# A change to a kernel

A Trainium2 kernel in raw Bass. Each change is traced through the code before it is run; then its result is given, and at the end why.

## The inputs

The reference program's inputs, by name, type and shape:

~~~text
x: float32 [8, 128, 512]
itok_B_0_7: int32 [8]
itok_B_2_6: int32 [8]
itok_B_0_23: int32 [8]
itok_Bx16_0_63: int32 [8, 16]
itok_B_207_1644: int32 [8]
L0_cond_W: float32 [512, 512]
L0_cond_Wr: float32 [8, 512]
L0_cond_A: float32 [8, 16, 512]
L0_cond_B: float32 [8, 512, 16]
L1_cond_W_gate: float32 [1376, 512]
L1_cond_W_up: float32 [1376, 512]
L1_cond_W_down: float32 [512, 1376]
L1_cond_A_gate: float32 [1, 16, 16, 512]
L1_cond_B_gate: float32 [1, 16, 1376, 16]
L1_cond_A_up: float32 [1, 16, 16, 512]
L1_cond_B_up: float32 [1, 16, 1376, 16]
L1_cond_A_down: float32 [1, 16, 16, 1376]
L1_cond_B_down: float32 [1, 16, 512, 16]
L2_cond_W: float32 [512, 512]
L2_cond_b: float32 [512]
L2_cond_lora_As: float32 [32, 512, 16]
L2_cond_lora_Bs: float32 [32, 16, 512]
L3_cond_Wq: float32 [4096, 512]
L3_cond_Wk: float32 [1024, 512]
L3_cond_Wv: float32 [1024, 512]
L3_cond_Wo: float32 [512, 4096]
L3_cond_q_norm_w: float32 [128]
L3_cond_k_norm_w: float32 [128]
L3_cond_k_cache: float32 [64, 32, 8, 128]
L3_cond_v_cache: float32 [64, 32, 8, 128]
~~~

## The kernel

This version passes the check below. Parts that the changes do not touch are left out, as marked.

~~~python
import concourse.bass as bass
from concourse import mybir
from contextlib import ExitStack
import numpy as np
P = 128
NB, T, D = 8, 128, 512
NT = NB * T
C = D // P
HALF = 512
E, R = 8, 16
F = 1376
FC = (F + P - 1) // P
FR = F - (FC - 1) * P
FG = F // R
HQ, HK, DH = 32, 8, 128
REP = HQ // HK
PAGES, PSIZE, NPP = 64, 32, 16
L = NPP * PSIZE
KC = L // P
KEYS = L + T
NGP = HK // 2
UNITS = 2 * NB
EPS = 1e-6
SCALE = 1.0 / float(np.sqrt(DH))
NEG = -1e30
TWO_PI = 2.0 * np.pi
ROUND = 1.5 * 2.0 ** 23
# ... lines 28 to 30 left out
K_ID, K_BM, K_IO, K_E, K_FR, K_P, K_END = 0, 128, 136, 648, 656, 720, 721
# ... lines 32 to 41 left out
ALU = mybir.AluOpType
ACT = mybir.ActivationFunctionType
AX = mybir.AxisListType
def build(nc, a, out):
    with ExitStack() as ctx:
        def sb(name, shape, dt=fp32):
            return ctx.enter_context(nc.sbuf_tensor(name, shape, dt))
# ... lines 49 to 52 left out
        ident_r = sb("ident_r", [P, P], fp32r)
        x_scratch = nc.dram_tensor("x_scratch", (NB, P, 2, C, T), fp32, kind="Internal").ap()
        tab_scratch = nc.dram_tensor("tab_scratch", (NB, P, 4, DH), fp32, kind="Internal").ap()
        banks = ctx.enter_context(nc.psum_tensor("banks", [P, 8, 512], fp32))
        with ExitStack() as early:
            def early_sb(name, shape):
                return early.enter_context(nc.sbuf_tensor(name, shape, fp32))
# ... lines 60 to 65 left out
def layers012(nc, a, const, xT_b, acc, ints, q_w, k_w, banks):
    ident = const[:, K_ID:K_BM]
    blockmask = const[:, K_BM:K_IO]
    def bank(n):
        return banks[:, n, :]
    with ExitStack() as part1:
        ctx = part1
        def sb(name, shape, dt=fp32, stack=ctx):
            return stack.enter_context(nc.sbuf_tensor(name, shape, dt))
        def sem(name):
            return ctx.enter_context(nc.semaphore(name))
        xT_a = acc[:, :, :].rearrange("p b d -> p (b d)").rearrange("p (c t) -> p c t", c=C)
        RAW = 8
# ... lines 79 to 130 left out
        def rows(src, n, m=P):
            return src[n * P:n * P + m, :]
        def blockwise(dst, n, m=P):
            return dst[:, :, n * P:n * P + m]
# ... lines 135 to 154 left out
        def fr(n):
            return P if n < FC - 1 else FR
# ... lines 157 to 209 left out
        AD_TAIL = [g for g, (k, n) in enumerate(groups) if k == "ad" and 4 * n + 4 > FC - 1][0]
        GATHERED = 16 * (6 * NB + 2 * NB)
        block = ctx.enter_context(nc.Block())
        @block.sync
        def _(sp):
            sp.dma_start(const[:, :], a["shape_constants"]).then_inc(consts_in, 16)
            for k, g in sorted(ring_groups.items()):
                if k >= RAW:
                    prev = ring_groups[k - RAW]
                    sp.wait_ge(tr_filled[prev % 2], prev // 2 + 1)
                dst, src = load_of(g)
                sp.dma_start(dst, src).then_inc(raw_in[k % RAW], 16)
# ... lines 222 to 232 left out
                def row(name):
                    return a[name][0][bass.ds(k, 1)].rearrange("o r d -> (o r) d")
# ... lines 235 to 273 left out
            def all_copied(g):
                pe.wait_ge(tr_evac[0], (g + 1) // 2)
                pe.wait_ge(tr_evac[1], g // 2)
# ... lines 277 to 356 left out
        def _(act):
            for g in range(0, END0, 2):
                copy_out(act, g)
            act.wait_ge(router_d, 1)
            nc.scalar.activation(rt[:, 0, :, 1], rt[:, 0, :, 0], ACT.Exp).then_inc(router_exp, 1)
            act.wait_ge(gateT_filled, 1)
            nc.scalar.mul(xT_b[:, 0, 0:HALF], bank(5), 2.0)
            nc.scalar.mul(xT_b[:, 0, HALF:], bank(6), 2.0).then_inc(gateT_evac, 1)
            for g in range(END0 + END0 % 2, END1, 2):
                copy_out(act, g)
            for n in range(2 * FC):
                m = fr(n % FC)
                act.wait_ge(gu_filled, n + 1)
                if n >= 2:
                    act.wait_ge(gu_evac, n - 1)
                nc.scalar.activation(silu[0:m, n % 2, :], bank(2 + 2 * (n % 2))[0:m, :], ACT.Silu).then_inc(silu_done, 1)
# ... lines 373 to 384 left out
            def per_tile(col):
                return col.to_broadcast([P, NB, E])
# ... lines 387 to 414 left out
            def block_of(x, k):
                return x[:, k % C, (k // C % 2) * HALF:(k // C % 2 + 1) * HALF]
            def residual(k, dst, src):
                dve.wait_ge(lin_filled, k + 1)
                nc.vector.tensor_tensor(block_of(dst, k), bank(6 + k % 2), block_of(src, k), ALU.add).then_inc(lin_evac, 1)
# ... lines 420 to 457 left out
def attention_setup(nc, const, xT, ints, q_w, k_w, banks, acc, lens, ident_r, x_scratch, tab_scratch):
    ident = const[:, K_ID:K_BM]
    def bank(n):
        return banks[:, n, :]
    with ExitStack() as ctx:
        def sb(name, shape, dt=fp32):
            return ctx.enter_context(nc.sbuf_tensor(name, shape, dt))
        def sem(name):
            return ctx.enter_context(nc.semaphore(name))
# ... lines 467 to 476 left out
        def _(sp):
            sp.wait_ge(split_ready, 1)
            for b in range(NB):
                sp.dma_start(x_scratch[b], xs[:, :, :, b * T:(b + 1) * T].bitcast(fp32)).then_inc(stored, 16)
            sp.wait_ge(tabs_ready, 2)
            sp.dma_start(tab_scratch.rearrange("b p k d -> p b k d"), tabs[:, :, :, :]).then_inc(stored, 16)
            sp.wait_ge(stored, 16 * (NB + 1))
        @block.tensor
        def _(pe):
            for t in range(NB):
                for c in range(C):
                    last = pe.transpose(bank(t)[:, c * P:(c + 1) * P], xT[:, c, t * T:(t + 1) * T], ident)
                last.then_inc(x_filled, 1)
        @block.scalar
        def _(act):
            nc.scalar.copy(xs[:, 0, :, :], xT[:, :, :]).then_inc(hi_ready, 1)
            act.wait_ge(ang_ready, 1)
            nc.scalar.activation(ang[:, 0:2, :], ang[:, 0:2, :], ACT.Sin).then_inc(sin_ready, 1)
            for t in range(NB):
                act.wait_ge(x_filled, t + 1)
                nc.scalar.copy(acc[:, t, :], bank(t)).then_inc(x_evac, 1)
# ... lines 498 to 500 left out
            def link(ins):
                n[0] += 1
                ins.then_inc(step, 1)
                dve.wait_ge(step, n[0])
# ... lines 505 to 528 left out
            def rows_of(x, lo):
                return x[:, lo:lo + h].rearrange("p (o i) -> p o i", o=1).to_broadcast([P, NB, h])
# ... lines 531 to 536 left out
def attention(nc, a, out, const, banks, acc, lens, ident_r, x_scratch, tab_scratch):
    ident = const[:, K_ID:K_BM]
    key_index = const[:, K_IO:K_E]
    def bank(n):
        return banks[:, n, :]
    QP, OUT, SNEW = bank(0), bank(2), bank(5)
    flat01 = banks[:, 0:2, :].rearrange("p n c -> p (n c)")
    QK5 = flat01[:, 0:5 * DH].rearrange("p (h d) -> p h d", h=5)
    KV = bank(1)[:, 0:2 * DH]
    VN = bank(1)[:, DH:2 * DH]
    KTN = bank(1)[:, 2 * DH:4 * DH].rearrange("p (k t) -> p k t", k=2)
    KTC = bank(6)
    QTH, QTL = bank(7), bank(0)
    P_HI, P_LO = (bank(6), bank(0)), (bank(7), bank(1))
    with ExitStack() as ctx:
        def sb(name, shape, dt=fp32):
            return ctx.enter_context(nc.sbuf_tensor(name, shape, dt))
        RING = 4
# ... lines 555 to 560 left out
        tab = sb("tab", [P, 4, DH])
# ... lines 562 to 564 left out
        mask = sb("mask", [P, L])
        unused = sb("unused", [P, REP])
        ss = sb("ss", [P, 3, 5])
        idle = sb("idle", [P, 1])
        half_power = sb("half_power", [P, 5])
        qn = sb("qn", [P, 5, DH])
        rope_a = sb("rope_a", [P, 5, DH])
        rope_b = sb("rope_b", [P, 5, DH])
        sq = rope_b
        qr = sb("qr", [P, 2, 5, DH], fp32r)
        qT = [sb(f"qT{s}", [P, 2, REP, T], fp32r) for s in range(2)]
        kT = [sb(f"kT{s}", [P, 2, KEYS], fp32r) for s in range(2)]
        v_new = [sb(f"v_new{s}", [P, DH]) for s in range(2)]
        v = [sb(f"v{s}", [P, 2, KC + 1, DH], fp32r) for s in range(2)]
        probs = sb("probs", [P, REP, KEYS])
        p_hi = sb("p_hi", [P, REP, KEYS], fp32r)
        p_lo = sb("p_lo", [P, REP, KEYS], fp32r)
        stat = sb("stat", [P, 3, REP])
        sums = sb("sums", [P, 4, REP])
        pT = [sb(f"pT{s}", [P, 2, REP * T], fp32r) for s in range(2)]
        oT = sb("oT", [P, 2, REP * T], fp32r)
        count = {}
        def sem(name, n=0):
            s = ctx.enter_context(nc.semaphore(name))
            if n:
                count[s.name] = n
            return s
# ... lines 592 to 597 left out
        squared = sem("squared", 1)
        summed, ms_ready = sem("summed", 1), sem("ms_ready", 1)
        inv_rms = sem("inv_rms", 1)
        qn_ready = sem("qn_ready", 1)
        crossed = sem("crossed", 1)
        rotated, qr_hi = sem("rotated", 1), sem("qr_hi", 1)
        roped = sem("roped", 1)
        v_hi, v_ready = sem("v_hi", 1), sem("v_ready", 1)
        ktc_filled, ktc_hi, ktc_evac = sem("ktc_filled", 1), sem("ktc_hi", 1), sem("ktc_evac", 1)
        qt_filled, qt_evac = sem("qt_filled", 1), sem("qt_evac", 1)
        snew_filled = sem("snew_filled", 1)
        s_filled = sem("s_filled", REP)
        newmax = sem("newmax", 2)
        masked = sem("masked", REP)
        exp_done = sem("exp_done", REP)
        total, inverse = sem("total", 1), sem("inverse", 1)
        p_hi_ready, p_split = sem("p_hi_ready", REP), sem("p_split", REP)
        pt_filled = sem("pt_filled", KC + 1)
        p_hi_evac, p_lo_evac = sem("p_hi_evac", KC + 1), sem("p_lo_evac", KC + 1)
        pv_done = sem("pv_done", KC + 1)
        o_hi, o_ready = sem("o_hi", 1), sem("o_ready", 1)
        out_filled, out_evac = sem("out_filled", 1), sem("out_evac", 1)
        def wait(eng, s, u, n=None):
            k = count[s.name]
            eng.wait_ge(s, (u + 2) * k + (k if n is None else n))
        def before_first(eng, sems):
            for s in sems:
                eng.sem_inc(s, 2 * count[s.name])
        def row_count(u, n):
            return (u + 2) * (n // 2)
        def loops(eng, prepare, front, unit, tail):
            with eng.Fori(0, NGP) as g:
                prepare(g)
                u0 = g * UNITS
                front(u0, 0)
                unit(u0, 0, 0, False, True)
                with eng.Fori(0, NB - 1) as b:
                    u = u0 + 2 * b
                    unit(u + 1, 1, b, True, True)
                    unit(u + 2, 0, b + 1, True, True)
                unit(u0 + UNITS - 1, 1, NB - 1, True, False)
                tail(u0 + UNITS - 1, 1, NB - 1)
        def pt_slot_free(eng, u, c):
            if c < 2:
                wait(eng, pv_done, u - 1)
            else:
                wait(eng, pv_done, u, c - 1)
        def flat(x):
            return x.rearrange("p h t -> p (h t)")
        block = ctx.enter_context(nc.Block())
        @block.sync
        def _(sp):
            sp.dma_start(pages[:, :], a["itok_Bx16_0_63"].rearrange("(o b) n -> o (b n)", o=1)).then_inc(pages_in, 16)
            sp.wait_ge(pages_in, 16)
            wq = a["L3_cond_Wq"].rearrange("(g n p) d -> g n p d", g=NGP, p=P)
            wk = a["L3_cond_Wk"].rearrange("(g n p) d -> g n p d", g=NGP, p=P)
            wv = a["L3_cond_Wv"].rearrange("(g n p) d -> g n p d", g=NGP, p=P)
            wo = a["L3_cond_Wo"].rearrange("(o p) (g j k) -> g o j p k", p=P, g=NGP, j=2)
            cache = {"k": a["L3_cond_k_cache"], "v": a["L3_cond_v_cache"]}
            with sp.Fori(0, NGP) as g:
                for n in range(20):
                    if n < 8:
                        src = wq[bass.ds(g, 1), n]
                    elif n < 12:
                        src = (wk if n < 10 else wv)[bass.ds(g, 1), n % 2]
                    else:
                        src = wo[bass.ds(g, 1), (n - 12) // 2, n % 2]
                    sp.wait_ge(wt_filled, g * 20 + n + 1)
                    sp.dma_start(w_raw[:, n % RING, :], src.rearrange("o p d -> (o p) d")).then_inc(w_in[n % RING], 16)
                with sp.Fori(0, NB) as b:
                    u = g * UNITS + 2 * b
                    row_pages = [sp.value_load(pages[0:1, bass.ds(b * NPP + n, 1)], min_val=0, max_val=PAGES - 1) for n in range(NPP)]
                    def gather(dst, kind, s):
                        for n in range(NPP):
                            sp.dma_start(dst[PSIZE * (n % 4):PSIZE * (n % 4 + 1), n // 4, :, :],
                                         cache[kind][bass.ds(row_pages[n], 1), :, bass.ds(2 * g, 2), :].rearrange("o s h d -> (o s) h d")).then_inc(s, 16)
                    wait(sp, proj_filled, u - 1)
                    sp.dma_start(xb[:, :, :, :].bitcast(fp32), x_scratch[bass.ds(b, 1)].rearrange("o p k c t -> (o p) k c t")).then_inc(row_in, 16)
                    wait(sp, qr_hi, u - 1)
                    sp.dma_start(tab[:, :, :], tab_scratch[bass.ds(b, 1)].rearrange("o p k d -> (o p) k d")).then_inc(row_in, 16)
                    wait(sp, ktc_filled, u - 1)
                    gather(k_raw, "k", k_in)
                    wait(sp, masked, u - 1)
                    sp.dma_start(len_b[:, :], lens[:, bass.ds(b, 1)]).then_inc(len_in, 16)
                    wait(sp, v_ready, u - 1)
                    gather(v_raw, "v", v_in)
            wait(sp, out_evac, NGP * UNITS - 1)
            sp.dma_start(out.rearrange("b t d -> t b d"), acc[:, :, :]).then_inc(out_stored, 16)
            sp.wait_ge(out_stored, 16)
        @block.tensor
        def _(pe):
            before_first(pe, [proj_filled, ktc_filled, qt_filled, snew_filled, s_filled, pt_filled, pv_done, out_filled])
            pe.sem_inc(wt_filled, RING)
            def product(dst, w, x, start, stop):
                pe.matmul(dst, w[0], x[0], start=start, stop=False)
                pe.matmul(dst, w[0], x[1], start=False, stop=False)
                return pe.matmul(dst, w[1], x[0], start=False, stop=stop)
            def halves(x, *at):
                return x[(slice(None), 0) + at], x[(slice(None), 1) + at]
            def turn(dst, src, identity=ident_r[:, :]):
                return pe.transpose(dst.bitcast(fp32r), src, identity)
            def prepare(g):
                for n in range(20):
                    pe.wait_ge(w_in[n % RING], (g * 5 + n // RING + 1) * 16)
                    if n < 2:
                        wait(pe, (p_hi_evac, p_lo_evac)[n], g * UNITS - 1)
                    else:
                        pe.wait_ge(wt_lo, g * 20 + n - 1)
                    for c in range(C):
                        last = pe.transpose(bank(6 + n % 2)[:, c * P:(c + 1) * P], w_raw[:, n % RING, c * P:(c + 1) * P], ident)
                    last.then_inc(wt_filled, 1)
                pe.wait_ge(wt_lo, (g + 1) * 20)
            def project(u, j):
                if j == 0:
                    pe.wait_ge(row_in, row_count(u, 32))
                wait(pe, qt_evac, u - 1)
                for c in range(C):
                    product(QP, halves(xb, c), halves(wqT, c, slice(j * REP * DH, (j + 1) * REP * DH)), c == 0, c == C - 1)
                for c in range(C):
                    last = product(KV, halves(xb, c), halves(wkvT, c, j), c == 0, c == C - 1)
                last.then_inc(proj_filled, 1)
            def cached_keys(u, j):
                if j == 0:
                    pe.wait_ge(k_in, row_count(u, 16 * NPP))
                for c in range(KC):
                    last = pe.transpose(KTC[:, c * P:(c + 1) * P], k_raw[:, c, j, :], ident)
                last.then_inc(ktc_filled, 1)
            def queries(u):
                wait(pe, roped, u)
                for h in range(REP):
                    turn(QTH[:, h * T:(h + 1) * T], qr[:, 0, h, :])
                for h in range(REP):
                    turn(QTL[:, h * T:(h + 1) * T], qr[:, 1, h, :])
                for k in range(2):
                    last = turn(KTN[:, k, :], qr[:, k, REP, :])
                last.then_inc(qt_filled, 1)
            def scores(u, s):
                q, k = qT[s], kT[s]
                wait(pe, qt_evac, u)
                wait(pe, ktc_evac, u)
                wait(pe, exp_done, u - 1)
                for h in range(REP):
                    last = product(SNEW[:, h * T:(h + 1) * T], halves(q, h), halves(k, slice(L, KEYS)), True, True)
                last.then_inc(snew_filled, 1)
                for h in range(REP):
                    if h < 2:
                        wait(pe, masked, u - 1, h + 3)
                    else:
                        wait(pe, masked, u, h - 1)
                    product(bank(3 + h % 2), halves(q, h), halves(k, slice(0, L)), True, True).then_inc(s_filled, 1)
            def values(u, j, c):
                wait(pe, p_hi_evac, u, c + 1)
                wait(pe, p_lo_evac, u, c + 1)
                product(OUT, halves(v[j], c), halves(pT[c % 2]), c == 0, c == KC).then_inc(pv_done, 1)
            def attend(u, j, follow):
                wait(pe, p_split, u)
                wait(pe, v_ready, u)
                wait(pe, out_evac, u - 1)
                for c in range(KC + 1):
                    if c == 1 and follow:
                        wait(pe, qn_ready, u + 2)
                    if c >= 2:
                        wait(pe, p_hi_evac, u, c - 1)
                        wait(pe, p_lo_evac, u, c - 1)
                    for half, dst in ((p_hi, P_HI), (p_lo, P_LO)):
                        for h in range(REP):
                            last = turn(dst[c % 2][:, h * T:(h + 1) * T], half[:, h, c * P:(c + 1) * P])
                    last.then_inc(pt_filled, 1)
                    if c >= 1:
                        values(u, j, c - 1)
                values(u, j, KC)
            def project_out(u, j):
                wait(pe, o_ready, u)
                for h in range(REP):
                    last = product(OUT, halves(oT, slice(h * T, (h + 1) * T)), halves(woT, j * REP + h), h == 0, h == REP - 1)
                last.then_inc(out_filled, 1)
            def front(u, j):
                project(u, j)
                cached_keys(u, j)
                queries(u)
            def tail(u, j, b):
                attend(u, j, False)
                project_out(u, j)
            def unit(u, j, b, attend_last, follow):
                if follow:
                    project(u + 1, 1 - j)
                scores(u, j)
                if attend_last:
                    attend(u - 1, 1 - j, follow)
                if follow:
                    cached_keys(u + 1, 1 - j)
                    queries(u + 1)
                if attend_last:
                    project_out(u - 1, 1 - j)
            loops(pe, prepare, front, unit, tail)
        @block.scalar
        def _(act):
            before_first(act, [squared, v_hi, ktc_hi, qt_evac, exp_done, p_hi_ready, p_hi_evac, o_hi])
            def prepare(g):
                for n in range(20):
                    act.wait_ge(wt_filled, g * 20 + n + 1 + RING)
                    nc.scalar.copy(place_of_weights(n, wqT, wkvT, woT)[:, 0], bank(6 + n % 2).rearrange("p (c t) -> p c t", c=C)).then_inc(wt_hi, 1)
            def squares(u, j):
                wait(act, proj_filled, u)
                wait(act, v_ready, u - 2)
                nc.scalar.copy(v_new[j][:, :], VN)
                wait(act, rotated, u - 1)
                nc.scalar.activation(sq[:, :, :], QK5, ACT.Square).then_inc(squared, 1)
            def cached_keys(u, j):
                wait(act, ktc_filled, u)
                wait(act, s_filled, u - 2)
                nc.scalar.copy(kT[j][:, 0, 0:L], KTC).then_inc(ktc_hi, 1)
            def queries(u, j):
                wait(act, qt_filled, u)
                nc.scalar.copy(flat(qT[j][:, 0, :, :]), QTH)
                nc.scalar.copy(flat(qT[j][:, 1, :, :]), QTL)
                nc.scalar.copy(kT[j][:, :, L:KEYS], KTN).then_inc(qt_evac, 1)
            def scale_probs(u, heads):
                wait(act, inverse, u)
                wait(act, pt_filled, u - 1)
                for h in heads:
                    nc.scalar.activation(p_hi[:, h, :], probs[:, h, :], ACT.Copy, scale=sums[:, 3, h:h + 1]).then_inc(p_hi_ready, 1)
            def split_values(u, j):
                if j == 0:
                    act.wait_ge(v_in, row_count(u, 16 * NPP))
                wait(act, pv_done, u - 2)
                wait(act, v_ready, u - 2)
                nc.scalar.copy(v[j][:, 0, 0:KC, :], v_raw[:, :, j, :])
                nc.scalar.copy(v[j][:, 0, KC, :], v_new[j][:, :]).then_inc(v_hi, 1)
            def exps(u, h):
                wait(act, masked, u, h + 1)
                nc.scalar.activation(probs[:, h, 0:L], probs[:, h, 0:L], ACT.Exp, bias=stat[:, 2, h:h + 1], scale=-1.0,
                                     accum_out=sums[:, 0, h:h + 1])
                nc.scalar.activation(probs[:, h, L:KEYS], SNEW[:, h * T:(h + 1) * T], ACT.Exp, bias=stat[:, 2, h:h + 1], scale=SCALE,
                                     accum_out=sums[:, 1, h:h + 1]).then_inc(exp_done, 1)
            def probs_out(u, c):
                wait(act, pt_filled, u, c + 1)
                pt_slot_free(act, u, c)
                nc.scalar.copy(pT[c % 2][:, 0, :], P_HI[c % 2]).then_inc(p_hi_evac, 1)
            def output(u):
                wait(act, pv_done, u)
                wait(act, out_filled, u - 1)
                nc.scalar.copy(oT[:, 0, :], OUT).then_inc(o_hi, 1)
            def front(u, j):
                squares(u, j)
                cached_keys(u, j)
                queries(u, j)
            def tail(u, j, b):
                for c in range(KC + 1):
                    probs_out(u, c)
                output(u)
            def unit(u, j, b, attend_last, follow):
                if follow:
                    squares(u + 1, 1 - j)
                exps(u, 0)
                exps(u, 1)
                for c in range(KC + 1):
                    if attend_last:
                        probs_out(u - 1, c)
                    if c < 2:
                        exps(u, 2 + c)
                if attend_last:
                    output(u - 1)
                if follow:
                    cached_keys(u + 1, 1 - j)
                scale_probs(u, (0, 1))
                if follow:
                    queries(u + 1, 1 - j)
                scale_probs(u, (2, 3))
                split_values(u, j)
            loops(act, prepare, front, unit, tail)
        @block.gpsimd
        def _(pool):
            before_first(pool, [inv_rms, crossed, rotated, qr_hi, roped, v_ready])
            pool.memset(half_power[:, :], -0.5).then_inc(power_set, 1)
            pool.wait_ge(power_set, 1)
            def carry_wait():
                nc.gpsimd.tensor_tensor(idle[:, :], half_power[:, 0:1], half_power[:, 0:1], ALU.add)
            def front(u, j):
                if j == 0:
                    pool.wait_ge(row_in, row_count(u, 32))
                wait(pool, ms_ready, u)
                wait(pool, qn_ready, u - 1)
                nc.gpsimd.tensor_tensor(ss[:, 2, :], ss[:, 1, :], half_power[:, :], ALU.pow).then_inc(inv_rms, 1)
                wait(pool, qn_ready, u)
                h = DH // 2
                nc.gpsimd.tensor_tensor(rope_a[:, 0:REP, :], qn[:, 0:REP, :], tab[:, 0:1, :].to_broadcast([P, REP, DH]), ALU.mult)
                nc.gpsimd.tensor_tensor(rope_a[:, REP, :], qn[:, REP, :], tab[:, 1, :], ALU.mult)
                for lo, of in ((0, h), (h, 0)):
                    nc.gpsimd.tensor_tensor(rope_b[:, 0:REP, lo:lo + h], qn[:, 0:REP, of:of + h], tab[:, 2:3, lo:lo + h].to_broadcast([P, REP, h]), ALU.mult)
                    last = nc.gpsimd.tensor_tensor(rope_b[:, REP, lo:lo + h], qn[:, REP, of:of + h], tab[:, 3, lo:lo + h], ALU.mult)
                last.then_inc(crossed, 1)
                wait(pool, crossed, u)
                nc.gpsimd.tensor_tensor(rope_a[:, :, :], rope_a[:, :, :], rope_b[:, :, :], ALU.add).then_inc(rotated, 1)
                wait(pool, rotated, u)
                wait(pool, qt_filled, u - 1)
                carry_wait()
                nc.gpsimd.tensor_copy(qr[:, 0, :, :], rope_a[:, :, :]).then_inc(qr_hi, 1)
                wait(pool, qr_hi, u)
                nc.gpsimd.tensor_tensor(qr[:, 1, :, :], rope_a[:, :, :], qr[:, 0, :, :].bitcast(fp32), ALU.subtract).then_inc(roped, 1)
            def split_values(u, j):
                wait(pool, v_hi, u)
                nc.gpsimd.tensor_tensor(v[j][:, 1, 0:KC, :], v_raw[:, :, j, :], v[j][:, 0, 0:KC, :].bitcast(fp32), ALU.subtract)
                nc.gpsimd.tensor_tensor(v[j][:, 1, KC, :], v_new[j][:, :], v[j][:, 0, KC, :].bitcast(fp32), ALU.subtract).then_inc(v_ready, 1)
            def nothing(*_):
                pass
            def unit(u, j, b, attend_last, follow):
                if follow:
                    front(u + 1, 1 - j)
                split_values(u, j)
            loops(pool, nothing, front, unit, nothing)
        @block.vector
        def _(dve):
            before_first(dve, [summed, ms_ready, qn_ready, ktc_evac, newmax, masked, total, inverse,
                               p_split, p_lo_evac, o_ready, out_evac])
            def prepare(g):
                for n in range(20):
                    dve.wait_ge(wt_hi, g * 20 + n + 1)
                    w = place_of_weights(n, wqT, wkvT, woT)
                    nc.vector.tensor_tensor(w[:, 1], bank(6 + n % 2).rearrange("p (c t) -> p c t", c=C), w[:, 0].bitcast(fp32), ALU.subtract).then_inc(wt_lo, 1)
            def mean_squares(u):
                wait(dve, squared, u)
                nc.vector.tensor_reduce(ss[:, 0, :], sq[:, :, :], AX.X, ALU.add).then_inc(summed, 1)
                wait(dve, summed, u)
                wait(dve, inv_rms, u - 1)
                nc.vector.tensor_scalar(ss[:, 1, :], ss[:, 0, :], 1.0 / DH, EPS, ALU.mult, ALU.add).then_inc(ms_ready, 1)
            def normed(u):
                wait(dve, inv_rms, u)
                wait(dve, rotated, u - 1)
                nc.vector.tensor_tensor(qn[:, :, :], QK5, ss[:, 2, :].rearrange("p (h o) -> p h o", o=1).to_broadcast([P, 5, DH]), ALU.mult).then_inc(qn_ready, 1)
            def new_maxima(u, s):
                if s == 0:
                    dve.wait_ge(len_in, row_count(u, 16))
                    nc.vector.tensor_scalar(mask[:, :], key_index, len_b[:, 0:1], NEG, ALU.is_ge, ALU.mult).then_inc(mask_ready, 1)
                    dve.wait_ge(mask_ready, (u + 2) // 2)
                wait(dve, snew_filled, u)
                wait(dve, exp_done, u - 1)
                nc.vector.tensor_reduce(stat[:, 0, :], SNEW.rearrange("p (h k) -> p h k", h=REP), AX.X, ALU.max).then_inc(newmax, 1)
                wait(dve, newmax, u, 1)
                nc.vector.tensor_scalar(stat[:, 1, :], stat[:, 0, :], -SCALE, None, ALU.mult).then_inc(newmax, 1)
                wait(dve, newmax, u, 2)
            def maxima(u, h):
                wait(dve, p_split, u - 1, h + 1)
                wait(dve, s_filled, u, h + 1)
                nc.vector.memset(unused[:, h:h + 1], 0.0)
                nc.vector.tensor_tensor_reduce(out=probs[:, h, 0:L], in0=bank(3 + h % 2), in1=mask[:, :], scale=-SCALE,
                                               scalar=stat[:, 1, h:h + 1], op0=ALU.add, op1=ALU.min,
                                               accum_out=stat[:, 2, h:h + 1]).then_inc(masked, 1)
            def inverse_sums(u):
                wait(dve, exp_done, u)
                nc.vector.tensor_tensor(sums[:, 2, :], sums[:, 0, :], sums[:, 1, :], ALU.add).then_inc(total, 1)
                wait(dve, total, u)
                nc.vector.reciprocal(sums[:, 3, :], sums[:, 2, :]).then_inc(inverse, 1)
            def split_probs(u, heads):
                for h in heads:
                    wait(dve, p_hi_ready, u, h + 1)
                    nc.vector.scalar_tensor_tensor(p_lo[:, h, :], probs[:, h, :], sums[:, 3, h:h + 1], p_hi[:, h, :].bitcast(fp32),
                                                   ALU.mult, ALU.subtract).then_inc(p_split, 1)
            def probs_out(u, c):
                wait(dve, pt_filled, u, c + 1)
                pt_slot_free(dve, u, c)
                nc.vector.tensor_copy(pT[c % 2][:, 1, :], P_LO[c % 2]).then_inc(p_lo_evac, 1)
            def output(u):
                wait(dve, o_hi, u)
                nc.vector.tensor_tensor(oT[:, 1, :], OUT, oT[:, 0, :].bitcast(fp32), ALU.subtract).then_inc(o_ready, 1)
            def add_out(u, b):
                wait(dve, out_filled, u)
                wait(dve, out_evac, u - 1)
                o = acc[:, bass.ds(b, 1), :].rearrange("p o d -> p (o d)")
                nc.vector.tensor_tensor(o, OUT, o, ALU.add).then_inc(out_evac, 1)
            def cached_keys(u, s):
                wait(dve, ktc_hi, u)
                nc.vector.tensor_tensor(kT[s][:, 1, 0:L], KTC, kT[s][:, 0, 0:L].bitcast(fp32), ALU.subtract).then_inc(ktc_evac, 1)
            def front(u, j):
                mean_squares(u)
                normed(u)
                cached_keys(u, j)
            def tail(u, j, b):
                for c in range(KC + 1):
                    probs_out(u, c)
                output(u)
                add_out(u, b)
            def unit(u, j, b, attend_last, follow):
                if follow:
                    mean_squares(u + 1)
                new_maxima(u, j)
                maxima(u, 0)
                if follow:
                    normed(u + 1)
                for h in range(1, REP):
                    maxima(u, h)
                if attend_last:
                    for c in range(KC + 1):
                        probs_out(u - 1, c)
                    output(u - 1)
                inverse_sums(u)
                if follow:
                    cached_keys(u + 1, 1 - j)
                split_probs(u, (0, 1))
                if attend_last:
                    add_out(u - 1, b if j == 1 else b - 1)
                split_probs(u, (2, 3))
            loops(dve, prepare, front, unit, tail)
_INS = ['x', 'itok_B_0_7', 'itok_B_2_6', 'itok_B_0_23', 'itok_Bx16_0_63', 'itok_B_207_1644', 'L0_cond_W', 'L0_cond_Wr', 'L0_cond_A',
        'L0_cond_B', 'L1_cond_W_gate', 'L1_cond_W_up', 'L1_cond_W_down', 'L1_cond_A_gate', 'L1_cond_B_gate', 'L1_cond_A_up',
# ... lines 1003 to 1005 left out
def kernel(**inputs):
# ... lines 1007 to 1014 left out
    for name, x in given.items():
        arrays[f"in_{name}"] = x
        args[name] = nc.dram_tensor(f"in_{name}", x.shape, _mybir.dt.from_np(x.dtype), kind="ExternalInput").ap()
    out = nc.dram_tensor("out_0", (NB, T, D), _mybir.dt.float32, kind="ExternalOutput").ap()
# ... lines 1019 to 1022 left out
~~~

## The check

Each version is built for the chip and then run in the instruction-level simulator with its race detector on. The run must end, and the outputs must be finite and agree with the reference within bounds. A version can fail by a data race, a semaphore race, a deadlock, NaN or inf, wrong values, a read of memory that it has not written, or a refusal by the build. The simulator fills memory that was never written with NaN and refuses most reads of bytes that still belong to an earlier tile.

## Change 1, to the kernel above

~~~diff
--- before.py
+++ after.py
@@ -544,10 +544,9 @@
     QK5 = flat01[:, 0:5 * DH].rearrange("p (h d) -> p h d", h=5)
     KV = bank(1)[:, 0:2 * DH]
     VN = bank(1)[:, DH:2 * DH]
-    KTN = bank(1)[:, 2 * DH:4 * DH].rearrange("p (k t) -> p k t", k=2)
-    KTC = bank(6)
-    QTH, QTL = bank(7), bank(0)
-    P_HI, P_LO = (bank(6), bank(0)), (bank(7), bank(1))
+    KTN = bank(1)[:, 2 * DH:2 * DH + T]
+    QT, KTC = bank(6), bank(7)
+    PT = (bank(6), bank(7))
     with ExitStack() as ctx:
         def sb(name, shape, dt=fp32):
             return ctx.enter_context(nc.sbuf_tensor(name, shape, dt))
@@ -565,20 +564,16 @@
         mask = sb("mask", [P, L])
         unused = sb("unused", [P, REP])
         ss = sb("ss", [P, 3, 5])
-        idle = sb("idle", [P, 1])
         half_power = sb("half_power", [P, 5])
         qn = sb("qn", [P, 5, DH])
-        rope_a = sb("rope_a", [P, 5, DH])
+        qr = sb("qr", [P, 5, DH])
         rope_b = sb("rope_b", [P, 5, DH])
         sq = rope_b
-        qr = sb("qr", [P, 2, 5, DH], fp32r)
         qT = [sb(f"qT{s}", [P, 2, REP, T], fp32r) for s in range(2)]
         kT = [sb(f"kT{s}", [P, 2, KEYS], fp32r) for s in range(2)]
         v_new = [sb(f"v_new{s}", [P, DH]) for s in range(2)]
         v = [sb(f"v{s}", [P, 2, KC + 1, DH], fp32r) for s in range(2)]
-        probs = sb("probs", [P, REP, KEYS])
-        p_hi = sb("p_hi", [P, REP, KEYS], fp32r)
-        p_lo = sb("p_lo", [P, REP, KEYS], fp32r)
+        probs = [sb(f"probs{s}", [P, REP, KEYS]) for s in range(2)]
         stat = sb("stat", [P, 3, REP])
         sums = sb("sums", [P, 4, REP])
         pT = [sb(f"pT{s}", [P, 2, REP * T], fp32r) for s in range(2)]
@@ -600,18 +595,17 @@
         inv_rms = sem("inv_rms", 1)
         qn_ready = sem("qn_ready", 1)
         crossed = sem("crossed", 1)
-        rotated, qr_hi = sem("rotated", 1), sem("qr_hi", 1)
-        roped = sem("roped", 1)
+        rotated = sem("rotated", 1)
         v_hi, v_ready = sem("v_hi", 1), sem("v_ready", 1)
         ktc_filled, ktc_hi, ktc_evac = sem("ktc_filled", 1), sem("ktc_hi", 1), sem("ktc_evac", 1)
-        qt_filled, qt_evac = sem("qt_filled", 1), sem("qt_evac", 1)
+        qt_filled, qt_hi, qt_evac = sem("qt_filled", 1), sem("qt_hi", 1), sem("qt_evac", 1)
         snew_filled = sem("snew_filled", 1)
         s_filled = sem("s_filled", REP)
         newmax = sem("newmax", 2)
         masked = sem("masked", REP)
         exp_done = sem("exp_done", REP)
         total, inverse = sem("total", 1), sem("inverse", 1)
-        p_hi_ready, p_split = sem("p_hi_ready", REP), sem("p_split", REP)
+        scaled = sem("scaled", REP)
         pt_filled = sem("pt_filled", KC + 1)
         p_hi_evac, p_lo_evac = sem("p_hi_evac", KC + 1), sem("p_lo_evac", KC + 1)
         pv_done = sem("pv_done", KC + 1)
@@ -673,7 +667,7 @@
                                          cache[kind][bass.ds(row_pages[n], 1), :, bass.ds(2 * g, 2), :].rearrange("o s h d -> (o s) h d")).then_inc(s, 16)
                     wait(sp, proj_filled, u - 1)
                     sp.dma_start(xb[:, :, :, :].bitcast(fp32), x_scratch[bass.ds(b, 1)].rearrange("o p k c t -> (o p) k c t")).then_inc(row_in, 16)
-                    wait(sp, qr_hi, u - 1)
+                    wait(sp, crossed, u - 1)
                     sp.dma_start(tab[:, :, :], tab_scratch[bass.ds(b, 1)].rearrange("o p k d -> (o p) k d")).then_inc(row_in, 16)
                     wait(sp, ktc_filled, u - 1)
                     gather(k_raw, "k", k_in)
@@ -694,14 +688,10 @@
                 return pe.matmul(dst, w[1], x[0], start=False, stop=stop)
             def halves(x, *at):
                 return x[(slice(None), 0) + at], x[(slice(None), 1) + at]
-            def turn(dst, src, identity=ident_r[:, :]):
-                return pe.transpose(dst.bitcast(fp32r), src, identity)
             def prepare(g):
                 for n in range(20):
                     pe.wait_ge(w_in[n % RING], (g * 5 + n // RING + 1) * 16)
-                    if n < 2:
-                        wait(pe, (p_hi_evac, p_lo_evac)[n], g * UNITS - 1)
-                    else:
+                    if n >= 2:
                         pe.wait_ge(wt_lo, g * 20 + n - 1)
                     for c in range(C):
                         last = pe.transpose(bank(6 + n % 2)[:, c * P:(c + 1) * P], w_raw[:, n % RING, c * P:(c + 1) * P], ident)
@@ -710,9 +700,10 @@
             def project(u, j):
                 if j == 0:
                     pe.wait_ge(row_in, row_count(u, 32))
-                wait(pe, qt_evac, u - 1)
+                wait(pe, qn_ready, u - 1)
                 for c in range(C):
                     product(QP, halves(xb, c), halves(wqT, c, slice(j * REP * DH, (j + 1) * REP * DH)), c == 0, c == C - 1)
+                wait(pe, qt_evac, u - 1)
                 for c in range(C):
                     last = product(KV, halves(xb, c), halves(wkvT, c, j), c == 0, c == C - 1)
                 last.then_inc(proj_filled, 1)
@@ -723,49 +714,37 @@
                     last = pe.transpose(KTC[:, c * P:(c + 1) * P], k_raw[:, c, j, :], ident)
                 last.then_inc(ktc_filled, 1)
             def queries(u):
-                wait(pe, roped, u)
+                wait(pe, rotated, u)
                 for h in range(REP):
-                    turn(QTH[:, h * T:(h + 1) * T], qr[:, 0, h, :])
-                for h in range(REP):
-                    turn(QTL[:, h * T:(h + 1) * T], qr[:, 1, h, :])
-                for k in range(2):
-                    last = turn(KTN[:, k, :], qr[:, k, REP, :])
-                last.then_inc(qt_filled, 1)
-            def scores(u, s):
-                q, k = qT[s], kT[s]
+                    pe.transpose(QT[:, h * T:(h + 1) * T], qr[:, h, :], ident)
+                pe.transpose(KTN, qr[:, REP, :], ident).then_inc(qt_filled, 1)
+            def new_scores(u, s):
                 wait(pe, qt_evac, u)
-                wait(pe, ktc_evac, u)
                 wait(pe, exp_done, u - 1)
                 for h in range(REP):
-                    last = product(SNEW[:, h * T:(h + 1) * T], halves(q, h), halves(k, slice(L, KEYS)), True, True)
+                    last = product(SNEW[:, h * T:(h + 1) * T], halves(qT[s], h), halves(kT[s], slice(L, KEYS)), True, True)
                 last.then_inc(snew_filled, 1)
+            def scores(u, s, h):
+                wait(pe, ktc_evac, u)
+                if h < 2:
+                    wait(pe, masked, u - 1, h + 3)
+                else:
+                    wait(pe, masked, u, h - 1)
+                product(bank(3 + h % 2), halves(qT[s], h), halves(kT[s], slice(0, L)), True, True).then_inc(s_filled, 1)
+            def turn_probs(u, j, c):
+                if c == 0:
+                    wait(pe, scaled, u)
+                if c >= 2:
+                    wait(pe, p_lo_evac, u, c - 1)
                 for h in range(REP):
-                    if h < 2:
-                        wait(pe, masked, u - 1, h + 3)
-                    else:
-                        wait(pe, masked, u, h - 1)
-                    product(bank(3 + h % 2), halves(q, h), halves(k, slice(0, L)), True, True).then_inc(s_filled, 1)
+                    last = pe.transpose(PT[c % 2][:, h * T:(h + 1) * T], probs[j][:, h, c * P:(c + 1) * P], ident)
+                last.then_inc(pt_filled, 1)
             def values(u, j, c):
-                wait(pe, p_hi_evac, u, c + 1)
+                if c == 0:
+                    wait(pe, v_ready, u)
+                    wait(pe, out_evac, u - 1)
                 wait(pe, p_lo_evac, u, c + 1)
                 product(OUT, halves(v[j], c), halves(pT[c % 2]), c == 0, c == KC).then_inc(pv_done, 1)
-            def attend(u, j, follow):
-                wait(pe, p_split, u)
-                wait(pe, v_ready, u)
-                wait(pe, out_evac, u - 1)
-                for c in range(KC + 1):
-                    if c == 1 and follow:
-                        wait(pe, qn_ready, u + 2)
-                    if c >= 2:
-                        wait(pe, p_hi_evac, u, c - 1)
-                        wait(pe, p_lo_evac, u, c - 1)
-                    for half, dst in ((p_hi, P_HI), (p_lo, P_LO)):
-                        for h in range(REP):
-                            last = turn(dst[c % 2][:, h * T:(h + 1) * T], half[:, h, c * P:(c + 1) * P])
-                    last.then_inc(pt_filled, 1)
-                    if c >= 1:
-                        values(u, j, c - 1)
-                values(u, j, KC)
             def project_out(u, j):
                 wait(pe, o_ready, u)
                 for h in range(REP):
@@ -776,14 +755,27 @@
                 cached_keys(u, j)
                 queries(u)
             def tail(u, j, b):
-                attend(u, j, False)
+                for c in range(KC + 1):
+                    turn_probs(u, j, c)
+                    if c >= 1:
+                        values(u, j, c - 1)
+                values(u, j, KC)
                 project_out(u, j)
             def unit(u, j, b, attend_last, follow):
                 if follow:
                     project(u + 1, 1 - j)
-                scores(u, j)
+                new_scores(u, j)
+                scores(u, j, 0)
+                scores(u, j, 1)
+                for c in range(KC + 1):
+                    if attend_last:
+                        turn_probs(u - 1, 1 - j, c)
+                    if c < 2:
+                        scores(u, j, 2 + c)
+                    if c >= 1 and attend_last:
+                        values(u - 1, 1 - j, c - 1)
                 if attend_last:
-                    attend(u - 1, 1 - j, follow)
+                    values(u - 1, 1 - j, KC)
                 if follow:
                     cached_keys(u + 1, 1 - j)
                     queries(u + 1)
@@ -792,7 +784,7 @@
             loops(pe, prepare, front, unit, tail)
         @block.scalar
         def _(act):
-            before_first(act, [squared, v_hi, ktc_hi, qt_evac, exp_done, p_hi_ready, p_hi_evac, o_hi])
+            before_first(act, [squared, v_hi, ktc_hi, qt_hi, exp_done, p_hi_evac, o_hi])
             def prepare(g):
                 for n in range(20):
                     act.wait_ge(wt_filled, g * 20 + n + 1 + RING)
@@ -809,14 +801,8 @@
                 nc.scalar.copy(kT[j][:, 0, 0:L], KTC).then_inc(ktc_hi, 1)
             def queries(u, j):
                 wait(act, qt_filled, u)
-                nc.scalar.copy(flat(qT[j][:, 0, :, :]), QTH)
-                nc.scalar.copy(flat(qT[j][:, 1, :, :]), QTL)
-                nc.scalar.copy(kT[j][:, :, L:KEYS], KTN).then_inc(qt_evac, 1)
-            def scale_probs(u, heads):
-                wait(act, inverse, u)
-                wait(act, pt_filled, u - 1)
-                for h in heads:
-                    nc.scalar.activation(p_hi[:, h, :], probs[:, h, :], ACT.Copy, scale=sums[:, 3, h:h + 1]).then_inc(p_hi_ready, 1)
+                nc.scalar.copy(kT[j][:, 0, L:KEYS], KTN)
+                nc.scalar.copy(flat(qT[j][:, 0, :, :]), QT).then_inc(qt_hi, 1)
             def split_values(u, j):
                 if j == 0:
                     act.wait_ge(v_in, row_count(u, 16 * NPP))
@@ -824,16 +810,16 @@
                 wait(act, v_ready, u - 2)
                 nc.scalar.copy(v[j][:, 0, 0:KC, :], v_raw[:, :, j, :])
                 nc.scalar.copy(v[j][:, 0, KC, :], v_new[j][:, :]).then_inc(v_hi, 1)
-            def exps(u, h):
+            def exps(u, h, s):
                 wait(act, masked, u, h + 1)
-                nc.scalar.activation(probs[:, h, 0:L], probs[:, h, 0:L], ACT.Exp, bias=stat[:, 2, h:h + 1], scale=-1.0,
+                nc.scalar.activation(probs[s][:, h, 0:L], probs[s][:, h, 0:L], ACT.Exp, bias=stat[:, 2, h:h + 1], scale=-1.0,
                                      accum_out=sums[:, 0, h:h + 1])
-                nc.scalar.activation(probs[:, h, L:KEYS], SNEW[:, h * T:(h + 1) * T], ACT.Exp, bias=stat[:, 2, h:h + 1], scale=SCALE,
+                nc.scalar.activation(probs[s][:, h, L:KEYS], SNEW[:, h * T:(h + 1) * T], ACT.Exp, bias=stat[:, 2, h:h + 1], scale=SCALE,
                                      accum_out=sums[:, 1, h:h + 1]).then_inc(exp_done, 1)
             def probs_out(u, c):
                 wait(act, pt_filled, u, c + 1)
                 pt_slot_free(act, u, c)
-                nc.scalar.copy(pT[c % 2][:, 0, :], P_HI[c % 2]).then_inc(p_hi_evac, 1)
+                nc.scalar.copy(pT[c % 2][:, 0, :], PT[c % 2]).then_inc(p_hi_evac, 1)
             def output(u):
                 wait(act, pv_done, u)
                 wait(act, out_filled, u - 1)
@@ -849,30 +835,26 @@
             def unit(u, j, b, attend_last, follow):
                 if follow:
                     squares(u + 1, 1 - j)
-                exps(u, 0)
-                exps(u, 1)
+                exps(u, 0, j)
+                exps(u, 1, j)
                 for c in range(KC + 1):
                     if attend_last:
                         probs_out(u - 1, c)
                     if c < 2:
-                        exps(u, 2 + c)
+                        exps(u, 2 + c, j)
+                if follow:
+                    cached_keys(u + 1, 1 - j)
                 if attend_last:
                     output(u - 1)
                 if follow:
-                    cached_keys(u + 1, 1 - j)
-                scale_probs(u, (0, 1))
-                if follow:
                     queries(u + 1, 1 - j)
-                scale_probs(u, (2, 3))
                 split_values(u, j)
             loops(act, prepare, front, unit, tail)
         @block.gpsimd
         def _(pool):
-            before_first(pool, [inv_rms, crossed, rotated, qr_hi, roped, v_ready])
+            before_first(pool, [inv_rms, crossed, rotated, v_ready])
             pool.memset(half_power[:, :], -0.5).then_inc(power_set, 1)
             pool.wait_ge(power_set, 1)
-            def carry_wait():
-                nc.gpsimd.tensor_tensor(idle[:, :], half_power[:, 0:1], half_power[:, 0:1], ALU.add)
             def front(u, j):
                 if j == 0:
                     pool.wait_ge(row_in, row_count(u, 32))
@@ -880,21 +862,16 @@
                 wait(pool, qn_ready, u - 1)
                 nc.gpsimd.tensor_tensor(ss[:, 2, :], ss[:, 1, :], half_power[:, :], ALU.pow).then_inc(inv_rms, 1)
                 wait(pool, qn_ready, u)
+                wait(pool, qt_filled, u - 1)
                 h = DH // 2
-                nc.gpsimd.tensor_tensor(rope_a[:, 0:REP, :], qn[:, 0:REP, :], tab[:, 0:1, :].to_broadcast([P, REP, DH]), ALU.mult)
-                nc.gpsimd.tensor_tensor(rope_a[:, REP, :], qn[:, REP, :], tab[:, 1, :], ALU.mult)
+                nc.gpsimd.tensor_tensor(qr[:, 0:REP, :], qn[:, 0:REP, :], tab[:, 0:1, :].to_broadcast([P, REP, DH]), ALU.mult)
+                nc.gpsimd.tensor_tensor(qr[:, REP, :], qn[:, REP, :], tab[:, 1, :], ALU.mult)
                 for lo, of in ((0, h), (h, 0)):
                     nc.gpsimd.tensor_tensor(rope_b[:, 0:REP, lo:lo + h], qn[:, 0:REP, of:of + h], tab[:, 2:3, lo:lo + h].to_broadcast([P, REP, h]), ALU.mult)
                     last = nc.gpsimd.tensor_tensor(rope_b[:, REP, lo:lo + h], qn[:, REP, of:of + h], tab[:, 3, lo:lo + h], ALU.mult)
                 last.then_inc(crossed, 1)
                 wait(pool, crossed, u)
-                nc.gpsimd.tensor_tensor(rope_a[:, :, :], rope_a[:, :, :], rope_b[:, :, :], ALU.add).then_inc(rotated, 1)
-                wait(pool, rotated, u)
-                wait(pool, qt_filled, u - 1)
-                carry_wait()
-                nc.gpsimd.tensor_copy(qr[:, 0, :, :], rope_a[:, :, :]).then_inc(qr_hi, 1)
-                wait(pool, qr_hi, u)
-                nc.gpsimd.tensor_tensor(qr[:, 1, :, :], rope_a[:, :, :], qr[:, 0, :, :].bitcast(fp32), ALU.subtract).then_inc(roped, 1)
+                nc.gpsimd.tensor_tensor(qr[:, :, :], qr[:, :, :], rope_b[:, :, :], ALU.add).then_inc(rotated, 1)
             def split_values(u, j):
                 wait(pool, v_hi, u)
                 nc.gpsimd.tensor_tensor(v[j][:, 1, 0:KC, :], v_raw[:, :, j, :], v[j][:, 0, 0:KC, :].bitcast(fp32), ALU.subtract)
@@ -909,7 +886,7 @@
         @block.vector
         def _(dve):
             before_first(dve, [summed, ms_ready, qn_ready, ktc_evac, newmax, masked, total, inverse,
-                               p_split, p_lo_evac, o_ready, out_evac])
+                               scaled, p_lo_evac, qt_evac, o_ready, out_evac])
             def prepare(g):
                 for n in range(20):
                     dve.wait_ge(wt_hi, g * 20 + n + 1)
@@ -936,11 +913,11 @@
                 wait(dve, newmax, u, 1)
                 nc.vector.tensor_scalar(stat[:, 1, :], stat[:, 0, :], -SCALE, None, ALU.mult).then_inc(newmax, 1)
                 wait(dve, newmax, u, 2)
-            def maxima(u, h):
-                wait(dve, p_split, u - 1, h + 1)
+            def maxima(u, h, s):
+                wait(dve, pt_filled, u - 2)
                 wait(dve, s_filled, u, h + 1)
                 nc.vector.memset(unused[:, h:h + 1], 0.0)
-                nc.vector.tensor_tensor_reduce(out=probs[:, h, 0:L], in0=bank(3 + h % 2), in1=mask[:, :], scale=-SCALE,
+                nc.vector.tensor_tensor_reduce(out=probs[s][:, h, 0:L], in0=bank(3 + h % 2), in1=mask[:, :], scale=-SCALE,
                                                scalar=stat[:, 1, h:h + 1], op0=ALU.add, op1=ALU.min,
                                                accum_out=stat[:, 2, h:h + 1]).then_inc(masked, 1)
             def inverse_sums(u):
@@ -948,15 +925,17 @@
                 nc.vector.tensor_tensor(sums[:, 2, :], sums[:, 0, :], sums[:, 1, :], ALU.add).then_inc(total, 1)
                 wait(dve, total, u)
                 nc.vector.reciprocal(sums[:, 3, :], sums[:, 2, :]).then_inc(inverse, 1)
-            def split_probs(u, heads):
+            def scale_probs(u, heads, s):
+                wait(dve, inverse, u)
                 for h in heads:
-                    wait(dve, p_hi_ready, u, h + 1)
-                    nc.vector.scalar_tensor_tensor(p_lo[:, h, :], probs[:, h, :], sums[:, 3, h:h + 1], p_hi[:, h, :].bitcast(fp32),
-                                                   ALU.mult, ALU.subtract).then_inc(p_split, 1)
+                    nc.vector.tensor_scalar(probs[s][:, h, :], probs[s][:, h, :], sums[:, 3, h:h + 1], None, ALU.mult).then_inc(scaled, 1)
             def probs_out(u, c):
-                wait(dve, pt_filled, u, c + 1)
-                pt_slot_free(dve, u, c)
-                nc.vector.tensor_copy(pT[c % 2][:, 1, :], P_LO[c % 2]).then_inc(p_lo_evac, 1)
+                wait(dve, p_hi_evac, u, c + 1)
+                nc.vector.tensor_tensor(pT[c % 2][:, 1, :], PT[c % 2], pT[c % 2][:, 0, :].bitcast(fp32), ALU.subtract).then_inc(p_lo_evac, 1)
+            def queries(u, s):
+                wait(dve, qt_hi, u)
+                nc.vector.tensor_tensor(kT[s][:, 1, L:KEYS], KTN, kT[s][:, 0, L:KEYS].bitcast(fp32), ALU.subtract)
+                nc.vector.tensor_tensor(flat(qT[s][:, 1, :, :]), QT, flat(qT[s][:, 0, :, :]).bitcast(fp32), ALU.subtract).then_inc(qt_evac, 1)
             def output(u):
                 wait(dve, o_hi, u)
                 nc.vector.tensor_tensor(oT[:, 1, :], OUT, oT[:, 0, :].bitcast(fp32), ALU.subtract).then_inc(o_ready, 1)
@@ -972,6 +951,7 @@
                 mean_squares(u)
                 normed(u)
                 cached_keys(u, j)
+                queries(u, j)
             def tail(u, j, b):
                 for c in range(KC + 1):
                     probs_out(u, c)
@@ -981,22 +961,27 @@
                 if follow:
                     mean_squares(u + 1)
                 new_maxima(u, j)
-                maxima(u, 0)
+                maxima(u, 0, j)
                 if follow:
                     normed(u + 1)
-                for h in range(1, REP):
-                    maxima(u, h)
-                if attend_last:
-                    for c in range(KC + 1):
+                maxima(u, 1, j)
+                for c in range(KC + 1):
+                    if attend_last:
                         probs_out(u - 1, c)
-                    output(u - 1)
-                inverse_sums(u)
+                    if c < 2:
+                        maxima(u, 2 + c, j)
+                    if c == 3:
+                        inverse_sums(u)
+                        scale_probs(u, (0, 1), j)
                 if follow:
                     cached_keys(u + 1, 1 - j)
-                split_probs(u, (0, 1))
+                if attend_last:
+                    output(u - 1)
+                if follow:
+                    queries(u + 1, 1 - j)
+                scale_probs(u, (2, 3), j)
                 if attend_last:
                     add_out(u - 1, b if j == 1 else b - 1)
-                split_probs(u, (2, 3))
             loops(dve, prepare, front, unit, tail)
 _INS = ['x', 'itok_B_0_7', 'itok_B_2_6', 'itok_B_0_23', 'itok_Bx16_0_63', 'itok_B_207_1644', 'L0_cond_W', 'L0_cond_Wr', 'L0_cond_A',
         'L0_cond_B', 'L1_cond_W_gate', 'L1_cond_W_up', 'L1_cond_W_down', 'L1_cond_A_gate', 'L1_cond_B_gate', 'L1_cond_A_up',
~~~

### Trace

1. The diff by hunk.
- PSUM names: KTN shrinks to one 128-column block of bank 1. QT is bank 6, KTC moves from bank 6 to bank 7, and PT is banks 6 and 7.
- SBUF: `idle`, `rope_a`, `p_hi`, `p_lo` go; `qr` becomes fp32 [P,5,DH]; `probs` becomes two slots.
- Semaphores: `qr_hi`, `roped`, `p_hi_ready`, `p_split` go; `qt_hi`, `scaled` come; `qt_evac` moves to vector.
- Sync: the `tab` reload waits on `crossed`.
- Tensor: two waits in `prepare` go, `project` waits on `qn_ready` then `qt_evac`, and `attend` splits into `turn_probs` and `values` interleaved with `scores`.
- Scalar: copies only high halves; `scale_probs` leaves.
- Pool: rope in place in `qr`, no split.
- Vector: does the low halves and the scaling, in a new order.

2. Space and build legality. `probs`, `p_hi`, `p_lo` were 3 × 10240 bytes per partition and are now 2 × 10240; `qr` halves and `rope_a` goes, so SBUF shrinks. The new vector operands are one PSUM and one SBUF input (`PT[c % 2], pT[c % 2][:, 0, :].bitcast(fp32)`), which meets the Trainium skill's PSUM page limit of at most one PSUM tensor input. Shapes: QT is 512 wide against flat `qT` of 4×128; KTN is 128 wide against `kT[s][:, 1, L:KEYS]`, 640−512. Pool's rope touches only `qr`, `qn`, `tab`, `rope_b`, all SBUF. The transposes take fp32 data and fp32 `ident` into fp32 banks, as `k_raw` does. Nothing here is refusable.

3. Initial counts. A wait for unit u needs (u+2)k+n, so each semaphore starts at 2k. `qt_hi` is in the scalar list; `scaled` and `qt_evac` are in the vector list; `rotated`, `crossed` remain in pool. For u=0, `maxima` waits `pt_filled` for u−2: 0·5+5=5, below the initial 10. `wait(pe, scaled, 0)` needs 12, which is 8 plus the four increments of unit 0. These agree.

4. `prepare` without its waits. Does it overwrite bank 6 or 7 while scalar or vector still reads PT? The tail ends with `values(u, j, KC)`, whose `wait(pe, p_lo_evac, u, c + 1)` needs all five low evacuations. Each follows `wait(dve, p_hi_evac, u, c + 1)`, so scalar's read is complete too. The last QT and KTC were released before `new_scores` and `scores` of unit u0+15. The removed waits were implied. At g=0 they were met by the initial increments.

5. Bank 6, middle trip u=5. Tensor runs `turn_probs(4, c)`; chunks 0, 2, 4 use bank 6. Chunk 2 waits `p_lo_evac` count 1 and chunk 4 count 3, releasing chunks 0 and 2. `values(4, KC)` releases chunk 4, then `queries(6)` writes QT. Unit 6 calls `turn_probs(5, 0)` only after `project(7)` or `new_scores(6)` has waited `qt_evac` of 6. In the tail, `new_scores(u0+15)` supplies the same wait. Bank 6 is exclusive.

6. Bank 7, same trip. Chunks 1 and 3 precede `cached_keys(6)`, with both evacuations waited. `turn_probs(5, 1)` in unit 6 follows `scores(6, 0)`, which holds `wait(pe, ktc_evac, u)`. In the first unit no probabilities are turned, and KTC(u0+1) follows the `ktc_evac` of u0 in the same way.

7. Banks 0 and 1. `project(u+1)` writes QP after `qn_ready(u)`, and `normed` is the last reader of QK5. Vector may still read KTN in bank 1 during the QP matmuls, but QP is bank 0 only; KV begins after `wait(pe, qt_evac, u - 1)`. Could KTN of u+1 be written while scalar reads VN or vector reads QK5 there? `queries` waits `rotated(u+1)`, which follows `qn_ready(u+1)`, which follows `squared`, issued after the VN copy on scalar's strict FIFO. Scalar's two reads of KTN and QT precede `qt_hi`, and vector waits that before reading the same banks. Dropping `attend`'s wait on `qn_ready` u+2 is right, since PT no longer lies in banks 0 and 1.

8. Banks 2 to 5. OUT: `values` c=0 waits `out_evac` u−1; `project_out` waits `o_ready`, itself after `o_hi`. Score banks 3 and 4: h=2 waits `masked` count 1, h=3 count 2, and h=0, 1 wait counts 3, 4 of the previous unit. SNEW waits all of `exp_done(u-1)`.

9. `probs` slots. Unit u writes slot j, last used by u−2. `wait(dve, pt_filled, u - 2)` means all five chunks of that unit were transposed, after `scaled`, after `exp_done`. Scalar's new-key exponentials follow `masked(u)`, so they inherit this order. Vector scales after `inverse`, which follows all four `exp_done`. `turn_probs` c=0 waits all four `scaled`. Hence no read precedes its write, and no byte is unwritten: 0:512 by `maxima`, 512:640 by `exps`.

10. `sums` and `stat`. `exps(u+1, h)` overwrites `sums[:, 0, h]` after `masked(u+1)`, and vector issued that after waiting `total(u)`. Could `reciprocal` of u+1 overwrite `sums[:, 3, :]` before `scale_probs(u, (2, 3))` read it? Before it, vector waits `p_hi_evac(u, ...)`, which needs `pt_filled(u)`, which needs `scaled(u)`. This is ordered by semaphores. `stat` row 2 is guarded by `exp_done` u−1 in `new_maxima`.

11. Rope in `qr`. `wait(pool, qt_filled, u - 1)` precedes the first write to `qr`, so tensor has read the old rows. The in-place add waits `crossed(u)`, which covers Pool's own earlier writes; the Trainium skill's warning about Pool cores concerns partitions of another core, and these are elementwise on the same partitions. `sq = rope_b`: squares of u+1 wait `rotated(u)`, incremented by the add that reads `rope_b`. `tab` is last read by the multiply that increments `crossed`, so the sync reload after it is safe. The removed `carry_wait` fed only `idle`.

12. `qT`, `kT`, `pT`. Slot 1−j of `qT` and the new part of `kT` were last read by scores of u−1, before `queries(u+1)` on tensor; the skill gives matmuls program-order completion. Scalar waits `qt_filled`, vector `qt_hi`. The KTN subtraction has no increment, but `qt_evac` sits on the next vector instruction of a strict FIFO queue. Vector's `pT` write dropped `pt_slot_free`, but scalar took that wait before raising `p_hi_evac`.

13. Deadlock, middle unit u. Vector `maxima` 0, 1 need scores 0, 1, issued before any turn. Vector's `probs_out(u-1, 0)` needs scalar after `exps` 0, 1, already possible. `maxima` 2 needs `scores(u, 2)`, issued right after `turn_probs` 0. Vector c=1 needs scalar after `exps(u, 2)`, which needs `masked` 3, given at c=0. `maxima` 3 needs scores 3, which precedes `values(u-1, 0)`. Scalar's `exps(u, 3)` then runs, and chunk 2 follows `p_lo_evac` 1 and `pv_done` 1. At c=3 all exponentials are issued, so `inverse_sums` proceeds. Afterwards scalar and vector both take `cached_keys`, `output`, `queries`; tensor takes `cached_keys`, `queries`, `project_out`, and `add_out` comes last. No cycle.

14. Unit 0, last unit and semaphores. With `attend_last` false, maxima 2 and 3 still run at c=0, 1 and scaling at c=3. The last unit skips follow and scales all heads; the tail then has `scaled`. For `row_in`, the next `xb` load follows `proj_filled(1)`, after `qn_ready(0)`, after Pool passed its wait at 32, so no later increment can meet that earlier wait. `place_of_weights` is left out, but its uses are unchanged.

15. Values. High plus low is still the fp32 number: `PT` minus its rounded copy, with scaling done once in fp32 before transposing. No precision is lost relative to before.

16. Weighing. No fault was found. The riskiest new access is the reuse of banks 6 and 7 by PT, QT, KTC and weights, closed by `wait(pe, p_lo_evac, u, c + 1)` and the `qt_evac` and `ktc_evac` waits. The forecast is a pass, with some residue for the many removed waits.

Verdict before the run: it passes the check (chance of passing: 87 in 100).

### Result

The version passed the check.

## Why change 1 passed

A near version failed with a data race:

~~~text
PsumBankConflict: PSUM bank conflict (core 0): Activation READ(banks) and the earlier PE WRITE(banks) both use PSUM bank 1, partitions 0-31, and nothing orders them: the earlier instruction is PE instruction #916 and engine Activation is only synchronized with PE instructions through #898.
Prior Instruction I-2847 :  PE Matmult out=[dt.float32@banks_set+512:[[4096, 128], [1, 256]]] in=[dt.float32r@wkvT_set+768:[[4096, 128], [1, 256]], dt.float32r@xb_set+640:[[1024, 128], [1, 128]]] start_tensor_calc=False stop_tensor_calc=False tile_size=(128, 128) tile_position=(0, 0) 
[cut]
~~~

From that version to this one:

~~~diff
--- before.py
+++ after.py
@@ -704,4 +704,5 @@
                 for c in range(C):
                     product(QP, halves(xb, c), halves(wqT, c, slice(j * REP * DH, (j + 1) * REP * DH)), c == 0, c == C - 1)
+                wait(pe, qt_evac, u - 1)
                 for c in range(C):
                     last = product(KV, halves(xb, c), halves(wkvT, c, j), c == 0, c == C - 1)
@@ -715,5 +716,4 @@
             def queries(u):
                 wait(pe, rotated, u)
-                wait(pe, qt_evac, u - 1)
                 for h in range(REP):
                     pe.transpose(QT[:, h * T:(h + 1) * T], qr[:, h, :], ident)
~~~

The easiest place to break was PSUM bank 1, which holds `KV = bank(1)[:, 0:2 * DH]` and, beside it, `KTN = bank(1)[:, 2 * DH:2 * DH + T]`. Unit u's KTN is read by scalar (`nc.scalar.copy(kT[j][:, 0, L:KEYS], KTN)`) and by vector, while tensor is free to run ahead into `project(u + 1, 1 - j)`. The columns are disjoint, but the bank is the same, and the Trainium skill's PSUM page says two engines may not use one bank and quadrant at once, whatever the address.

The passing version puts `wait(pe, qt_evac, u - 1)` between the QP matmuls and the KV matmuls. `qt_evac` is raised by vector after `qt_hi`, so both readers of KTN are finished. The QP matmuls need no such wait because they write bank 0 only and wait on `qn_ready`.

The near version had that wait in `queries`, after the KV matmuls. Its message names a PE matmul from `wkvT` and `xb` into `banks_set+512`, which is bank 1, and a scalar read of bank 1 that nothing orders with it. The scalar instruction is cut from the message; likely it is the KTN copy. Moving the wait ahead of KV removes the pair.

On a chip. No chip run of this version is shown, and a pass in the simulator leaves that open.

The trace in hindsight. The forecast was right. Step 7 decided it: "KV begins after `wait(pe, qt_evac, u - 1)`" is the line the near version lacked at that place. Step 4 is wrong only in saying that the tail ends with `values(u, j, KC)`: `project_out(u, j)` follows it, but that writes bank 2 only, so the argument about banks 6 and 7 holds. The result settles the doubt left in step 16 about the many removed waits, as far as this simulator run goes. `place_of_weights` in step 14 was left out, but its calls are unchanged.

To carry over. When a wait is moved or PSUM regions are repacked, check by bank and quadrant, not by columns: every write into a bank must follow the last read by each other engine of any tile sharing that bank and quadrant.
